# A change to a kernel

A Trainium2 kernel in Tile for eight cores. Each change is traced through the code before it is run; then its result is given, and at the end why.

## The reference

~~~python
import numpy as np
import jax
import jax.numpy as jnp
def _softmax(x, axis=-1):
    return jax.nn.softmax(x, axis=axis)
def _gelu(x):
    return jax.nn.gelu(x, approximate=True)
def _silu(x):
    return jax.nn.silu(x)
def _sigmoid(x):
    return jax.nn.sigmoid(x)
def _layernorm(x, axis=-1, eps=1e-05):
    m = jnp.mean(x, axis=axis, keepdims=True)
    v = jnp.var(x, axis=axis, keepdims=True)
    return (x - m) / jnp.sqrt(v + eps)
def _scatter_add(tgt, idx, src, axis=0):
    return tgt.at[idx].add(src)
def _segment_sum(src, seg, n):
    return jax.ops.segment_sum(src, seg, n)
kernel_name = 'mk_rec_standalone_d1_rec_r8_4ff927'
def setup_float32(seed: int=0):
    np.random.seed(seed)
    _w = jnp.asarray
    def _rec_inputs():
        import jax
        import jax.numpy as jnp
        _rk = jax.random.key(0)
        r_feature_emb = -0.000611745 + 1.00059 * jax.random.normal(jax.random.fold_in(_rk, 1), (512, 39, 64), jnp.float32)
        return r_feature_emb
    r_feature_emb = _rec_inputs()
    def _L0_rec_setup():
        import jax, jax.numpy as jnp
        import numpy as np
        B, F, D = (1024, 39, 64)
        UNITS = [64, 64, 64]
        key = jax.random.key(0)
        ks = jax.random.split(key, 16)
        inp = {'feature_emb': jax.random.normal(ks[0], (B, F, D), dtype=jnp.float32)}
        for i in range(3):
            inp[f'gw{i + 1}'] = jax.random.normal(ks[1 + i], (D, D), dtype=jnp.float32) * (1.0 / np.sqrt(D))
            inp[f'gb{i + 1}'] = jnp.zeros((D,), dtype=jnp.float32)
        m_prev = F
        for i, u in enumerate(UNITS):
            fan_in = F * m_prev
            inp[f'cw{i + 1}'] = jax.random.normal(ks[5 + i], (u, F, m_prev), dtype=jnp.float32) * (1.0 / np.sqrt(fan_in))
            inp[f'cb{i + 1}'] = jnp.zeros((u,), dtype=jnp.float32)
            m_prev = u
        inp['fcW'] = jax.random.normal(ks[9], (1, sum(UNITS)), dtype=jnp.float32) * (1.0 / np.sqrt(sum(UNITS)))
        inp['fcb'] = jnp.zeros((1,), dtype=jnp.float32)
        return inp
    _L0_rec_all = _L0_rec_setup()
    _L0_rec_in = {k: v for k, v in _L0_rec_all.items() if k in ('gw1', 'gb1', 'gw2', 'gb2', 'gw3', 'gb3', 'cw1', 'cb1', 'cw2', 'cb2', 'cw3', 'cb3', 'fcW', 'fcb')}
    del _L0_rec_all
    return {'r_feature_emb': r_feature_emb, 'L0_rec_gw1': _L0_rec_in['gw1'], 'L0_rec_gb1': _L0_rec_in['gb1'], 'L0_rec_gw2': _L0_rec_in['gw2'], 'L0_rec_gb2': _L0_rec_in['gb2'], 'L0_rec_gw3': _L0_rec_in['gw3'], 'L0_rec_gb3': _L0_rec_in['gb3'], 'L0_rec_cw1': _L0_rec_in['cw1'], 'L0_rec_cb1': _L0_rec_in['cb1'], 'L0_rec_cw2': _L0_rec_in['cw2'], 'L0_rec_cb2': _L0_rec_in['cb2'], 'L0_rec_cw3': _L0_rec_in['cw3'], 'L0_rec_cb3': _L0_rec_in['cb3'], 'L0_rec_fcW': _L0_rec_in['fcW'], 'L0_rec_fcb': _L0_rec_in['fcb']}
def reference_float32(r_feature_emb, L0_rec_gw1, L0_rec_gb1, L0_rec_gw2, L0_rec_gb2, L0_rec_gw3, L0_rec_gb3, L0_rec_cw1, L0_rec_cb1, L0_rec_cw2, L0_rec_cb2, L0_rec_cw3, L0_rec_cb3, L0_rec_fcW, L0_rec_fcb):
    import jax
    import jax.numpy as jnp
    def _L0_rec_ref(feature_emb, gw1, gb1, gw2, gb2, gw3, gb3, cw1, cb1, cw2, cb2, cw3, cb3, fcW, fcb):
        import jax, jax.numpy as jnp
        import numpy as np
        B, F, D = (1024, 39, 64)
        UNITS = [64, 64, 64]
        X0 = feature_emb
        X = X0
        layers = [(gw1, gb1, cw1, cb1), (gw2, gb2, cw2, cb2), (gw3, gb3, cw3, cb3)]
        pools = []
        for gw, gb, cw, cb in layers:
            H = jnp.einsum('bhd,de->bhe', X0, gw) + gb
            Xn = jnp.einsum('bhd,bmd,ohm->bod', H, X, cw) + cb[None, :, None]
            pools.append(Xn.sum(axis=-1))
            X = Xn
        rep = jnp.concatenate(pools, axis=-1)
        return rep @ fcW.T + fcb
    y = _L0_rec_ref(r_feature_emb, L0_rec_gw1, L0_rec_gb1, L0_rec_gw2, L0_rec_gb2, L0_rec_gw3, L0_rec_gb3, L0_rec_cw1, L0_rec_cb1, L0_rec_cw2, L0_rec_cb2, L0_rec_cw3, L0_rec_cb3, L0_rec_fcW, L0_rec_fcb)
    return y
_drawn_inputs = setup_float32
def setup_float32(seed=0):
    import zlib
    import numpy as np
    out = dict(_drawn_inputs(seed))
    spreads = {'L0_rec_gb1': (0.0, 0.1),
     'L0_rec_gb2': (0.0, 0.1),
     'L0_rec_gb3': (0.0, 0.1),
     'L0_rec_cb1': (0.0, 0.1),
     'L0_rec_cb2': (0.0, 0.1),
     'L0_rec_cb3': (0.0, 0.1)}
    factors = {}
    for name, (base, spread) in spreads.items():
        noise = np.random.default_rng([zlib.crc32(name.encode()), seed]).standard_normal(out[name].shape)
        drawn = base * np.exp(spread * noise) if base else spread * noise
        out[name] = jnp.asarray(drawn.astype(out[name].dtype))
    for name, factor in factors.items():
        out[name] = (out[name] * factor).astype(out[name].dtype)
    return out
def setup_inputs():
    return {k: jnp.asarray(v).astype(jnp.bfloat16) for k, v in setup_float32(0).items()}
def reference(**inputs):
    out = reference_float32(**{k: v.astype(jnp.float32) for k, v in inputs.items()})
    return jax.tree.map(lambda v: v.astype(jnp.bfloat16), out)
~~~

## The kernel

This version passes the check below. Parts that the changes do not touch are left out, as marked.

~~~python
from contextlib import ExitStack
import concourse.bass as bass
import concourse.tile as tile
from concourse import mybir
from concourse.masks import make_identity
BF = mybir.dt.bfloat16
F32 = mybir.dt.float32
AF = mybir.ActivationFunctionType
ALU = mybir.AluOpType
NT = 32
CT = 8
# ... lines 12 to 21 stand in the diff
class Plan:
    LAT = 0.12
    START = {"POOL": 0.58, "DVE": 0.19, "SP": 0.12}
    def __init__(self, slots):
        self.tasks = []
        self.by = {}
        self.slots = {k: list(range(n)) for k, n in slots.items()}
        self.users = {}
        self.kind = {}
        self.where = {}
    def add(self, name, eng, dur, deps=(), fn=None, key=0.0, alloc=(), uses=(), nbytes=None, alts=None):
        t = dict(alts=alts or {}, eng0=eng, name=name, eng=eng, dur=dur, deps=list(deps), fn=fn, key=key, alloc=list(alloc), nbytes=nbytes,
                 uses=list(uses), seq=len(self.tasks))
        assert name not in self.by, name
        self.tasks.append(t)
        self.by[name] = t
        for kind, buf in t["alloc"]:
            self.kind[buf] = kind
            self.users.setdefault(buf, set()).add(name)
        for buf in t["uses"]:
            self.users.setdefault(buf, set()).add(name)
    def run(self):
        fin, queues, free = {}, {}, dict(self.START)
# ... lines 45 to 56 left out
        while pending:
# ... lines 58 to 62 left out
            for e in list(queues):
# ... lines 64 to 67 left out
                for entry in q:
                    _, _, dur, t = entry
# ... lines 70 to 78 left out
                    for kind, _ in t["alloc"]:
                        need[kind] = need.get(kind, 0) + 1
                    if any(len(self.slots[k]) < n for k, n in need.items()):
                        continue
                    for kind, buf in t["alloc"]:
                        self.where[buf] = self.slots[kind].pop(0)
                    end = now + dur
                    t["eng"], t["dur"] = e, dur
# ... lines 87 to 93 stand in the diff
                        f = end + self.LAT
                    fin[t["name"]] = f
                    for buf in {b for _, b in t["alloc"]} | set(t["uses"]):
                        left[buf].discard(t["name"])
                        if not left[buf]:
                            last = max(fin[n] for n in self.users[buf])
                            release.append((last, self.kind[buf], self.where[buf]))
                            nxt.append(last)
# ... lines 102 to 117 left out
        for _, t in self.order:
            if t["fn"] is not None:
                t["fn"](t["eng"]) if t["alts"] else t["fn"]()
def kernel(tc, ins, outs):
    nc = tc.nc
    x = ins["r_feature_emb"]
    gw = [ins[f"L0_rec_gw{i}"] for i in (1, 2, 3)]
    gb = [ins[f"L0_rec_gb{i}"] for i in (1, 2, 3)]
    cw = [ins[f"L0_rec_cw{i}"] for i in (1, 2, 3)]
    cb = [ins[f"L0_rec_cb{i}"] for i in (1, 2, 3)]
    fcW, fcb = ins["L0_rec_fcW"], ins["L0_rec_fcb"]
    out = outs[0]
    with ExitStack() as es:
        es.enter_context(nc.allow_non_contiguous_dma(reason="small strided loads"))
        const = es.enter_context(tc.sbuf_pool(name="const", bufs=1))
# ... lines 133 to 181 stand in the diff
            return pools[P.kind[buf]][P.where[buf]]
        def PSV(buf, parts, shape, dt):
            t = small[:, 200:512] if P.kind[buf] == "Q" else banks[P.kind[buf]][P.where[buf]]
            n = 1
            for d in shape:
                n *= d
            v = t[0:parts, :] if dt == F32 else t[0:parts, :].bitcast(dt)
            v = v[:, 0:n]
            if len(shape) == 2:
                v = v.rearrange("p (a b) -> p a b", b=shape[1])
            return v
        def copy(eng, dst, src):
            (nc.scalar.copy if eng == "ACT" else nc.vector.tensor_copy)(dst, src)
# ... lines 195 to 309 stand in the diff
                nc.tensor.matmul(ps[:, q:q + 1], lhsT=cw3s[:, 2 * q:2 * q + 2, :].rearrange("p a b -> p (a b)"), rhs=fcs[:, 2:3], start=True, stop=True)
            nc.tensor.matmul(ps[0:64, 19:20], lhsT=cw3s[:, 38, :], rhs=fcs[:, 2:3], start=True, stop=True)
        def f_w3t():
            ps = PSV("w3p", 128, [20], F32)
            v = w3t[:].rearrange("p (q a) -> p q a", a=2)
# ... lines 315 to 343 stand in the diff
        def f_wcs():
            nc.scalar.copy(wc[:], small[0:40, 128:129])
# ... lines 346 to 353 stand in the diff
                nc.tensor.transpose(ps[:, t, :], B(src)[:, t, :], ident[:])
        gwd = lambda i: [f"wg{i}"]
        for c in range(NCH):
            g, q = c // 2 * 2, c % 2
            for i in (2, 1) if (1, c) in DMAH else (2,):
                k = (-5.95, -5.94, 1.1, 1.2)[c] + (0.05 if i == 1 else 0)
                hr, xh, b, hb = f"hr{i}{c}", f"xh{i}{c}", f"hw{i}{c}", f"hq{i}{c}"
                P.add(f"hqp{i}{c}", "PE", 0.2, [f"xc{c}"] + gwd(i), lambda i=i, c=c, hb=hb: f_hps(hb, i, c), k, [("Q", hb)])
                def f_hq(e, i=i, hb=hb, xh=xh):
                    dst, src = B(xh)[:, :, 0:39], PSV(hb, 128, [CT, 39], F32)
                    if e == "ACT":
                        nc.scalar.activation(dst, src, AF.Identity, bias=gbs[i][:])
                    else:
                        nc.vector.tensor_scalar(dst, src, gbs[i][:], None, ALU.add)
                P.add(f"hqe{i}{c}", "ACT", 0.45, [f"hqp{i}{c}", "mset3"], f_hq, -4, [("xh", xh)], uses=[hb], alts={"DVE": (0.45, 50)})
                P.add(f"hwp{i}{c}", "PE", 0.57, [f"hqe{i}{c}", "ident"], lambda b=b, xh=xh: f_hrow(b, xh), -4, [("S", b)], uses=[xh])
                def f_e(e, i=i, c=c, b=b, hr=hr):
                    copy(e, XM(1, c)[0:40, :] if i == 2 else B(hr)[:], PSV(b, 40, [CN], BF))
                P.add(f"h{i}e{c}", "ACT", 0.92, [f"hwp{i}{c}"], f_e, -4, [("hr", hr)] if i == 1 else [], uses=[b], alts={"DVE": (0.6, 50)})
                if i == 2:
# ... lines 374 to 423 stand in the diff
            h = HOP(c, 2) if (l, c) in DMAH else B(f"hsb{s}")[:]
            (nc.gpsimd if e == "POOL" else nc.vector).tensor_tensor(out=B(f"pp{s}{kg}")[:], in0=h, in1=XR(l, c)[:, kg, :], op=ALU.mult)
        todo = {}
        started = set()
        def f_C(s, items):
            l = STEPS[s][0]
            acc = PSV(f"acc{s}", 128, [CT, 64], F32)
# ... lines 431 to 439 stand in the diff
            copy(e, B(f"X1_{c}")[:], PSV(f"acc{s}", 128, [CT, 64], F32))
        def f_g(c):
            for t in range(CT):
                nc.tensor.matmul(small[:, c * CT + t:c * CT + t + 1], lhsT=XM(1, c)[0:40, t * 128:(t + 1) * 128],
                                 rhs=wc[:], start=True, stop=True)
        def f_pf(s, c):
            z = PSV(f"acc{s}", 128, [CT, 64], F32) if c == NCH - 1 else B(f"zs{c}")[:]
            nc.vector.tensor_tensor(out=B(f"pf{c}")[:], in0=z, in1=B(f"X1_{c}")[:], op=ALU.mult)
        def f_zs(s, c):
            nc.scalar.copy(B(f"zs{c}")[:], PSV(f"acc{s}", 128, [CT, 64], F32))
        def f_cs(c):
# ... lines 451 to 486 stand in the diff
                    n4 = 4 - k0
                    items = []
                    if k0:
                        if not dm:
                            P.add(f"hsb{s}", "ACT", 0.92, [f"T{s}2"], lambda s=s: f_hsb(s), s - 1.8, [("hsb", f"hsb{s}")], uses=[f"T{s}2"])
# ... lines 492 to 510 stand in the diff
            else:
                P.add(f"g{c}", "PE", 0.26, [f"h2e{c}", "wcs"], lambda c=c: f_g(c), s + 0.1)
                if c < NCH - 1:
                    P.add(f"zs{c}", "ACT", 0.5, cds, lambda s=s, c=c: f_zs(s, c), s, [("zs", f"zs{c}")], uses=[f"acc{s}"])
                    P.add(f"pf{c}", "DVE", 0.34, [f"zs{c}", f"X1_{c}"], lambda s=s, c=c: f_pf(s, c), s + 0.9, [("pf", f"pf{c}")], uses=[f"zs{c}", f"X1_{c}"])
                else:
                    P.add(f"pf{c}", "DVE", 0.63, cds + [f"X1_{c}"], lambda s=s, c=c: f_pf(s, c), s, [("pf", f"pf{c}")], uses=[f"acc{s}", f"X1_{c}"])
                P.add(f"cs{c}", "PE", 0.2, [f"pf{c}", "mset4"], lambda c=c: f_cs(c), s + 0.5, uses=[f"pf{c}"])
# ... lines 519 to 537 left out
        with tc.collective(replica_groups=[list(range(8))], shared_outs=[every[:]], sems=1) as cc:
            (recv,) = cc.sems
            cc.remote_dma_broadcast_einops(every[:], mine[:], remote_sem=recv, repeat="R p f -> S p R f")
            cc.wait_inc(recv, 16, acquire=[every[:]])
        nc.sync.dma_start(out=out[:, :].rearrange("n a -> (n a)").unsqueeze(0), in_=every[:].rearrange("p r f -> p (r f)"))
~~~

## The check

Each version is built for the chip and then run in the instruction-level simulator with its race detector on. The run must end, and the outputs must be finite and agree with the reference within bounds. A version can fail by a data race, a semaphore race, a deadlock, NaN or inf, wrong values, a read of memory that it has not written, or a refusal by the build. The simulator fills memory that was never written with NaN and refuses most reads of bytes that still belong to an earlier tile. Tile gives a tile its slot at its first write; tiles of one tag take their slots in the order in which the code first writes them, while other ready work may be reordered; a deadlock over slots is found when the kernel is built.

## Change 1, to the kernel above

~~~diff
--- before.py
+++ after.py
@@ -12,10 +12,10 @@
 NCH = NT // CT
 CN = CT * 128
 ROW = 39 * 64
-WARM = 40
+WARM = 20
 STEPS = [(0, 0, 4), (0, 1, 4), (0, 2, 4), (0, 3, 4), (1, 0, 4), (1, 1, 4), (1, 2, 4), (1, 3, 4)]
 NS = len(STEPS)
-DMAH = {(1, 0), (1, 1), (1, 2), (1, 3)}
+DMAH = {(1, 1), (1, 2), (1, 3)}
 SOF = {(l, c): s for s, (l, c, _) in enumerate(STEPS)}
 def input_shard_spec():
     return {"r_feature_emb": (("core_a", "core_b", "hbm"), None, None)}
@@ -87,7 +87,7 @@
                     free[e] = end
                     if t["nbytes"] is not None:
                         x0 = max(end + (0.65 if e == "SP" else 1.1), dma_free)
-                        dma_free = x0 + t["nbytes"] / 360e3
+                        dma_free = x0 + t["nbytes"] / 331e3
                         f = dma_free + 0.95
                         ring[e].append(f)
                     else:
@@ -133,49 +133,50 @@
         dram = es.enter_context(tc.tile_pool(name="dram", bufs=1, space=bass.MemoryType.DRAM))
         psp = es.enter_context(tc.psum_pool(name="psp", bufs=1))
         es.enter_context(tc.manual_schedule())
-        NB = dict(T=3, S=1, H=1, Q=1, acc=2, hp=4, hp2=2, hr=2, xh=2, pr=4, prs=5, pp=6, hsb=2, x1s=4, zs=2, pf=2)
+        NB = dict(T=3, S=1, H=1, Q=1, acc=2, hp=2, hr=2, xh=2, pr=4, pl=4, pp=6, hsb=2, x1s=4, zs=2, pf=2)
         P = Plan(NB)
         wg = [const.tile([128, 128], BF, name=f"wg{i}") for i in range(3)]
         gbs = [const.tile([128, 1], BF, name=f"gbs{i}") for i in range(3)]
         cw1s = const.tile([64, 39, 39], BF, name="cw1s")
-        cw1p = const.tile([64, 13, 120], BF, name="cw1p")
+        cw1p = const.tile([64, 14, 128], BF, name="cw1p")
         cw2s = const.tile([64, 39, 64], BF, name="cw2s")
         cw3s = const.tile([64, 39, 64], BF, name="cw3s")
-        cw2p = const.tile([64, 13, 120], BF, name="cw2p")
+        cw2p = const.tile([64, 14, 128], BF, name="cw2p")
         fcs = const.tile([64, 3], BF, name="fcs")
-        cbs = const.tile([64, 2], BF, name="cbs")
+        cbs = const.tile([64, 3], BF, name="cbs")
         fcbs = const.tile([1, 1], BF, name="fcbs")
         ident = const.tile([128, 128], BF, name="ident")
         blk = const.tile([128, 2], BF, name="blk")
         blkf = const.tile([128, 2], F32, name="blkf")
         xc = [const.tile([128, CT, 39], BF, name=f"xc{c}") for c in range(NCH)]
         groups = [(0, 0, 1), (0, 1, 1), (0, 2, 2), (1, 0, 2), (1, 2, 2)]
-        xrt = [[const.tile([120 if l else 121, 4, 2 * CN], BF, name=f"xr{l}_{u}") for u in range(2)] for l in range(2)]
-        xrg = {(l, c): xrt[l][c // 2][0:120, :, (c % 2) * CN:(c % 2 + n) * CN] for l, c, n in groups}
-        hop = {g: t for g, t in ((0, xrt[0][0]), (2, xrt[0][1])) if (1, g) in DMAH}
-        if len(hop) == 1:
-            hop = {2: xrt[0][0]}
-        hdg = {c: dram.tile([40, 2 * CN], BF, name=f"hd{c}") for c in hop}
+        xrt = [[const.tile([128, 4, 2 * CN], BF, name=f"xr{l}_{u}") for u in range(2)] for l in range(2)]
+        xrg = {(l, c): xrt[l][c // 2][:, :, (c % 2) * CN:(c % 2 + n) * CN] for l, c, n in groups}
+        HU = {1: (1, xrt[0][0][:, :, 0:CN], [0]), 2: (2, xrt[0][1], [2, 3])}
+        hdg = {g: dram.tile([40, n * CN], BF, name=f"hd{g}") for g, (n, _, _) in HU.items()}
+        unit = {g + q: (g, q) for g, (n, _, _) in HU.items() for q in range(n)}
         xd0 = dram.tile([40, NCH * CN], BF, name="xd0")
         xdg = {(l, c): xd0[:, c * CN:(c + n) * CN] if l == 0 else dram.tile([40, n * CN], BF, name=f"xd{l}_{c}")[:] for l, c, n in groups}
         gof = {(l, c + q): (l, c, q) for l, c, n in groups for q in range(n)}
-        xmt = [const.tile([121, NCH * CN], BF, name=f"xm{l}") for l in range(2)]
+        xmt = [const.tile([40, NCH * CN], BF, name=f"xm{l}") for l in range(2)]
+        xlo = [const.tile([64, NCH, CN // 2], BF, name=f"xlo{l}") for l in range(2)]
+        LOC = {c: n for n, c in enumerate(sorted(c for _, c in DMAH))}
+        hlo = const.tile([64, len(LOC), CN // 2], BF, name="hlo")
         def XM(l, c, n=1):
             return xmt[l][:, c * CN:(c + n) * CN]
         def XR(l, c):
             _, g, q = gof[l, c]
             return xrg[l, g][:, :, q * CN:(q + 1) * CN]
         def HOP(c, hg):
-            return hop[c // 2 * 2][0:121 if hg == 3 else 120, hg, (c % 2) * CN:(c % 2 + 1) * CN]
-        w = [const.tile([121, 13, 64], BF, name=f"w{l}") for l in range(2)]
-        ones = const.tile([32, 64], BF, name="ones")
-        oned = dram.tile([1, 2 * CN], BF, name="oned")
+            g, q = unit[c]
+            return hlo[:, LOC[c], :] if hg == 3 else HU[g][1][:, hg, q * CN:(q + 1) * CN]
+        w = [const.tile([128, 14, 64], BF, name=f"w{l}") for l in range(2)]
         w3t = const.tile([64, 40], BF, name="w3t")
         wc = const.tile([40, 1], BF, name="wc")
         kc = const.tile([1, 1], F32, name="kc")
         small = psp.tile([128, 512], F32, name="small")
-        shapes = dict(hp=([128, CT, 128], BF), hp2=([128, CT, 248], BF), pr=([120, 4, CN], BF), prs=([121, CN], BF), pp=([120, CN], BF),
-                      hsb=([120, CN], BF), x1s=([128, CT, 64], BF), zs=([128, CT, 64], BF), hr=([40, CN], BF), xh=([128, CT, 128], BF), pf=([128, CT, 64], BF))
+        shapes = dict(hp=([128, 4, CT, 128], BF), pr=([128, 4, CN], BF), pl=([64, CN // 2], BF), pp=([128, CN], BF),
+                      hsb=([128, CN], BF), x1s=([128, CT, 64], BF), zs=([128, CT, 64], BF), hr=([40, CN], BF), xh=([128, CT, 128], BF), pf=([128, CT, 64], BF))
         pools = {k: [const.tile(sh, dt, name=f"{k}{n}") for n in range(NB[k])] for k, (sh, dt) in shapes.items()}
         banks = {k: [psp.tile([128, 512], F32, name=f"ps{k}{n}") for n in range(NB[k])] for k in ("T", "S", "H", "acc")}
         def B(buf):
@@ -195,115 +196,132 @@
         issue = {"SP": nc.sync, "POOL": nc.gpsimd}
         def dma(name, q, dst, src, nbytes, key, deps=(), dur=0.56):
             P.add(name, q, dur if q == "SP" else 0.53, deps, lambda e=q: issue[e].dma_start(out=dst, in_=src), key, nbytes=nbytes,
-                  alts={"SP": (dur, key)} if q == "POOL" else {"POOL": (0.55, key if name[:4] == "br00" else key + 20)} if key < -6 else {})
+                  alts={} if name in ("xm00_0", "xd0") else {"SP": (dur, key)} if q == "POOL" else {"POOL": (0.55, key if name[:4] == "br00" else key + 20)} if key < -6 else {})
         nc.scalar.preload_act_table(AF.Identity)
         P.add("ident", "POOL", 0.5, (), lambda: make_identity(nc, ident[:]), -9.75)
         def x_rows(c, n, rows):
             return bass.AP(x, c * 2 * CT * ROW, [[64, rows], [ROW, n * 2 * CT], [1, 64]])
         def split(ap):
             return ap.rearrange("h (b d) -> h b d", d=64)
-        dma("xm00_0", "SP", split(XM(0, 0)[0:40]), x_rows(0, 1, 40), 82e3, -10.1)
-        dma("xd0", "SP", split(xdg[0, 0]), x_rows(0, 1, 40), 82e3, -10)
-        dma("xd1", "POOL", split(xdg[0, 1]), x_rows(1, 1, 40), 82e3, -9.7)
-        dma("xd2", "SP", split(xdg[0, 2])[0:39], x_rows(2, 2, 39), 164e3, -6.75)
+        dma("xm00_0", "SP", split(XM(0, 0)[0:40]), x_rows(0, 1, 40), 157e3, -10.1)
+        dma("xd0", "SP", split(xdg[0, 0]), x_rows(0, 1, 40), 157e3, -10)
+        dma("xd1", "POOL", split(xdg[0, 1]), x_rows(1, 1, 40), 157e3, -9.7)
+        dma("xd2", "SP", split(xdg[0, 2])[0:39], x_rows(2, 2, 39), 320e3, -6.75)
         dma("xd2r", "SP", split(xdg[0, 2])[39:40], bass.AP(x, 0, [[64, 1], [64, 4 * CT], [1, 64]]), 4e3, -6.74)
         for i, k in ((0, -9.8), (2, -7.5), (1, -7)):
             q = "POOL"
-            dma(f"gw{i}", q, wg[i][0:64, 0:64], gw[i][:, :], 8e3, k, ["mset"])
+            dma(f"gw{i}", q, wg[i][0:64, 0:64], gw[i][:, :], 16e3, k, ["mset"])
             dma(f"gb{i}", q, gbs[i][0:64, :], gb[i][:].unsqueeze(1), 1e3, k)
             def f_dup(i=i):
                 nc.vector.tensor_copy(wg[i][64:128, 64:128], wg[i][0:64, 0:64])
                 nc.vector.tensor_copy(gbs[i][64:128, :], gbs[i][0:64, :])
             P.add(f"wg{i}", "DVE", 0.16, [f"gw{i}", f"gb{i}"], f_dup, -15)
         dma("cw1", "SP", cw1s[:], cw[0][:, :, :], 195e3, -9.6)
-        dma("cw3", "SP", cw3s[:], cw[2][:, :, :], 320e3, -4.95)
-        dma("cw2", "SP", cw2s[:], cw[1][:, :, :], 320e3, -4.94)
-        dma("fc", "SP", fcs[:], fcW[:, :].rearrange("a (g o) -> o (a g)", g=3), 10e3, -4.96)
+        dma("cw3", "SP", cw3s[:], cw[2][:, :, :], 320e3, -5.65)
+        dma("cw2", "SP", cw2s[:], cw[1][:, :, :], 320e3, -5.64)
+        dma("fc", "SP", fcs[:], fcW[:, :].rearrange("a (g o) -> o (a g)", g=3), 10e3, -5.66)
         for i in (1, 2):
             dma(f"cb{i}", "SP", cbs[:, i - 1:i], cb[i][:].unsqueeze(1), 4e3, -1)
-        dma("w0b", "SP", w[0][120:121, 12, :], cb[0][:].unsqueeze(0), 1e3, -6.5, dur=0.38)
-        dma("w1b", "SP", w[1][120:121, 12, :], fcW[:, 0:64], 1e3, -1)
+        dma("cb0", "SP", cbs[:, 2:3], cb[0][:].unsqueeze(1), 4e3, -6.6)
         dma("fcb", "SP", fcbs[:], fcb[:].unsqueeze(0), 1e3, -1)
         def f_mset():
             for i in range(3):
                 nc.vector.memset(wg[i][0:64, 64:128], 0.0)
                 nc.vector.memset(wg[i][64:128, 0:64], 0.0)
-        def f_mset2():
-            for t in pools["hp2"]:
-                nc.vector.memset(t[:, :, 240:248], 0.0)
+        onec = const.tile([128, 1], BF, name="onec")
+        def fill(e, dst, one=False):
+            if e == "DVE":
+                nc.vector.memset(dst, 1.0 if one else 0.0)
+            else:
+                n = dst.shape[2]
+                src = onec[:].unsqueeze(1).to_broadcast([128, CT, n]) if one else warm[:, 0:n].unsqueeze(1).to_broadcast([128, CT, n])
+                nc.scalar.copy(dst, src)
+        def f_mset2(e):
             for t in pools["hp"]:
-                nc.vector.memset(t[:, :, 120:128], 0.0)
-                nc.vector.memset(t[:, :, 120:121], 1.0)
-        def f_mset3():
+                fill(e, t[:, 3].rearrange("p a b -> p (a b)")[:, 0:CT * 32].rearrange("p (u r) -> p u r", r=32)[:, :, 24:32], True)
+        def f_ones(e, t):
+            t = t.rearrange("p a n -> p (a n)")
+            if e == "DVE":
+                nc.vector.memset(t.bitcast(F32), 1.0019378662109375)
+            else:
+                nc.scalar.copy(t, onec[0:64, :].to_broadcast([64, t.shape[1]]))
+        def f_mset3(e):
             for t in pools["xh"]:
-                nc.vector.memset(t[:, :, 40:128], 0.0)
-                nc.vector.memset(t[:, :, 39:40], 1.0)
+                fill(e, t[:, :, 40:128])
+                fill(e, t[:, :, 39:40], True)
         def f_mset0():
-            nc.vector.memset(ones[:], 1.0)
+            nc.vector.memset(onec[:], 1.0)
         warm = const.tile([128, 512], BF, name="warm")
         P.add("mset0", "DVE", 0.27, (), lambda: nc.vector.memset(warm[:], 0.0), -30)
         P.add("mset1", "DVE", 0.1, ["mset0"], f_mset0, -25)
-        P.add("one", "SP", 0.38, ["mset1"], lambda: nc.sync.dma_start(out=oned[0, :].rearrange("(a b) -> a b", b=64), in_=ones[:]), -6.74, nbytes=4e3)
-        for l in range(2):
-            dma(f"one{l}", "SP", xmt[l][120:121, :].rearrange("p (a n) -> p a n", a=2), oned[:].unsqueeze(1).to_broadcast([1, 2, 2 * CN]),
-                4e3, -6.4 if l == 0 else -1, ["one"], dur=0.38)
         def f_warm():
             nc.tensor.matmul(PSV("warm", 128, [256], F32), lhsT=warm[:, 0:128], rhs=warm[:, 256:512], start=True, stop=True)
         for n in range(WARM):
             P.add(f"warm{n}", "PE", 0.215, ["mset0"] + (["warm0"] if n else []), f_warm, -40 + 0.01 * n if n == 0 else 1000 + n, [("acc", "warm")] if n == 0 else [], uses=["warm"] if n else [])
         def f_mset4():
-            nc.vector.memset(cw1p[:], 0.0)
             nc.vector.memset(blk[:], 0.0)
             nc.vector.memset(blk[0:64, 0:1], 1.0)
             nc.vector.memset(blk[64:128, 1:2], 1.0)
             nc.vector.tensor_copy(blkf[:], blk[:])
+        def f_mset5():
+            nc.vector.memset(cw1p[:, 0:12, 0:110].rearrange("o (g k) (i j) -> o g k i j", k=4, j=10)[:, :, 3, :, 9:10], 0.0)
+            nc.vector.memset(cw1p[:, 12:14, :], 0.0)
+            nc.vector.memset(cw2p[:, 12:14, :], 0.0)
+        for nm, t in (("mx0", xlo[0]), ("mx1", xlo[1]), ("mh", hlo)):
+            n = t[:].shape[1] * CN // 2
+            P.add(nm, "ACT", 0.22 + n / 1400, ["mset1"], lambda e, t=t: f_ones(e, t[:]), {"mx0": -15, "mx1": -14, "mh": -13}[nm], alts={"DVE": (0.06 + n / 1920, 50)})
         P.add("mset", "DVE", 0.35, ["mset0"], f_mset, -28)
-        P.add("mset2", "DVE", 0.75, ["mset0"], f_mset2, -18)
-        P.add("mset4", "DVE", 1.1, ["mset0"], f_mset4, -17)
-        P.add("mset3", "DVE", 0.8, ["mset0"], f_mset3, -16)
+        P.add("mset2", "ACT", 0.55, ["mset0", "mset1"], f_mset2, -18, alts={"DVE": (0.25, 50)})
+        P.add("mset5", "DVE", 0.4, ["mset0"], f_mset5, -17)
+        P.add("mset3", "ACT", 1.4, ["mset0", "mset1"], f_mset3, -16, alts={"DVE": (0.8, 50)})
+        P.add("mset4", "DVE", 0.4, ["mset0"], f_mset4, -3)
         def f_xT(c):
             ps = PSV(f"xT{c}", 128, [CT, 40], BF)
             for t in range(CT):
                 nc.tensor.transpose(ps[:, t, :], XM(0, c)[0:40, t * 128:(t + 1) * 128], ident[0:40, 0:40])
         for c in range(NCH):
-            P.add(f"xT{c}", "PE", 0.45, ["ident", ("xm00_0", "xm01_0", "xm02_0", "xm02_0")[c]], lambda c=c: f_xT(c), -10 if c == 0 else -2.6 + .1 * c, [("S", f"xT{c}")])
+            P.add(f"xT{c}", "PE", 0.35, ["ident", ("xm00_0", "xm01_0", "xm02_0", "xm02_0")[c]], lambda c=c: f_xT(c), -10 if c == 0 else -2.6 + .1 * c, [("S", f"xT{c}")])
             P.add(f"xc{c}", "ACT" if c else "DVE", 0.43 if c else 0.3, [f"xT{c}"], lambda e="DVE", c=c: copy(e, xc[c][:], PSV(f"xT{c}", 128, [CT, 40], BF)[:, :, 0:39]),
                   -10 + 2.3 * c, uses=[f"xT{c}"], alts={"DVE": (0.3, 50)} if c else {})
-        def bcast(l, c, n, key, queues="s" * 12):
+        def bcast(l, c, n, key, queues="s" * 13):
             deps = [f"xd{c}"] + ["xd2r"] * (c == 2) if l == 0 else [f"xsb{c + q}" for q in range(n)]
-            v = xdg[l, c].rearrange("(g j) n -> j g n", j=10)
             for i, q in enumerate(queues):
-                dma(f"br{l}{c}_{i}", "SP" if q == "s" else "POOL", xrg[l, c][i * 10:i * 10 + 10, :, :], v, 81920 * n, key + 0.001 * i, deps, dur=0.38)
+                nr, p0 = (10, 10 * i) if i < 11 else (9, 110 + 9 * (i - 11))
+                v = xdg[l, c][0:4 * nr].rearrange("(g j) n -> j g n", j=nr)
+                dma(f"br{l}{c}_{i}", "SP" if q == "s" else "POOL", xrg[l, c][p0:p0 + nr, :, :], v, 8192 * nr * n, key + 0.001 * i, deps, dur=0.38)
             if l == 0 and c:
                 dma(f"xm0{c}_0", "SP", XM(0, c, n)[0:40, :], xdg[0, c], 82e3 * n, -8.4 if c == 1 else -6, deps, dur=0.38)
-            if (l, c) == (0, 1):
-                return
-            if (l, c) == (0, 2):
-                deps, c, n, src, key = deps + ["xd1"], 1, 3, xd0[:, CN:], -5.9
-            else:
-                src = xdg[l, c]
-                key = -8.5 if l == 0 else key + 0.15
-            for q in range(1, 3):
-                dma(f"xm{l}{c}_{q}", "SP", XM(l, c, n)[q * 40:q * 40 + 40, :], src, 82e3 * n, key, deps, dur=0.38)
+            k = {0: -8.6, 1: -6.6, 2: -5.65}[c] if l == 0 else key + 0.05
+            xls = dram.tile([24, n * CN], BF, name=f"xls{l}{c}")
+            dma(f"sx{l}{c}", "SP", xls[:].rearrange("(s k) n -> s k n", k=4), xdg[l, c][36:40].unsqueeze(0).to_broadcast([6, 4, n * CN]), 49e3 * n, k, deps, dur=0.56)
+            for q in range(n):
+                for b in range(2):
+                    o = q * CN + b * CN // 2
+                    dma(f"xl{l}{c + q}_{b}", "SP", xlo[l][32 * b:32 * b + 24, c + q, :], xls[:, o:o + CN // 2], 25e3, k + 0.1 + 0.01 * q, [f"sx{l}{c}", f"mx{l}"], dur=0.38)
         for l, c, n in groups:
             if (l, c) == (0, 0):
-                bcast(l, c, n, -9.4, "spsspsspsspp")
+                bcast(l, c, n, -9.4, "spsspsspssppp")
             else:
-                bcast(l, c, n, {(0, 1): -6.7, (0, 2): -5.7}.get((l, c), -5 if c == 0 else 1.5), "sspssspssssp" if (l, c) == (0, 1) else "s" * 12)
+                bcast(l, c, n, {(0, 1): -6.7, (0, 2): -5.7}.get((l, c), -5 if c == 0 else 1.5), "sspssspsssspp" if (l, c) == (0, 1) else "s" * 13)
         def f_cw1p():
-            main = cw1p[:, 0:12, :].rearrange("o (k g) (i j) -> o g k i j", k=4, j=10)
+            main = cw1p[:, 0:12, 0:110].rearrange("o (g k) (i j) -> o k i g j", k=4, j=10)
             for kg in range(4):
                 nj = min(10, 39 - kg * 10)
-                nc.vector.tensor_copy(main[:, :, kg, :, 0:nj],
-                                      cw1s[:, 0:36, kg * 10:kg * 10 + nj].rearrange("o (g i) j -> o g i j", i=12))
-            nc.vector.tensor_copy(cw1p[:, 12, :].rearrange("o (i j) -> o i j", j=40)[:, :, 0:39], cw1s[:, 36:39, :])
+                nc.vector.tensor_copy(main[:, kg, :, :, 0:nj], cw1s[:, 0:33, kg * 10:kg * 10 + nj].rearrange("o (i g) j -> o i g j", g=3))
+            for i in (11, 12):
+                p0 = 110 + 9 * (i - 11)
+                nc.vector.tensor_copy(cw1p[:, 0:12, p0:p0 + 9].rearrange("o (g k) j -> o g k j", k=4),
+                                      cw1s[:, 3 * i:3 * i + 3, 0:36].rearrange("o g (k j) -> o g k j", j=9))
+            for b in range(2):
+                nc.vector.tensor_copy(cw1p[:, 12 + b, 32 * b:32 * b + 24].rearrange("o (s k) -> o s k", k=4)[:, :, 0:3], cw1s[:, 33:39, 36:39])
+                nc.vector.tensor_copy(cw1p[:, 12 + b, 32 * b + 24:32 * b + 25], cbs[:, 2:3])
         def f_w1T():
-            pw = PSV("w1T", 120, [13, 64], BF)
-            for q in range(13):
+            pw = PSV("w1T", 128, [14, 64], BF)
+            for q in range(14):
                 nc.tensor.transpose(pw[:, q, :], cw1p[:, q, :], ident[0:64, 0:64])
-        P.add("cw1p", "DVE", 0.8, ["cw1", "mset4", "xc0"], f_cw1p, -4)
+        P.add("cw1p", "DVE", 1.3, ["cw1", "mset5", "xc0", "cb0"], f_cw1p, -4)
         P.add("w1T", "PE", 0.86, ["cw1p", "ident", "hps0"], f_w1T, -3, [("S", "w1T")])
-        P.add("w1", "DVE", 0.5, ["w1T"], lambda: nc.vector.tensor_copy(w[0][0:120], PSV("w1T", 120, [13, 64], BF)), -3, uses=["w1T"])
+        P.add("w1", "DVE", 0.5, ["w1T"], lambda: nc.vector.tensor_copy(w[0][:], PSV("w1T", 128, [14, 64], BF)), -3, uses=["w1T"])
         def f_w3():
             ps = PSV("w3p", 128, [20], F32)
             for q in range(19):
@@ -315,29 +333,35 @@
             nc.vector.tensor_copy(v[:, :, 0], ps[0:64, 0:20])
             nc.vector.tensor_copy(v[:, 0:19, 1], ps[64:128, 0:19])
             nc.vector.tensor_copy(w3t[:, 39:40], fcs[:, 1:2])
-        P.add("w3", "PE", 0.65, ["cw3", "fc"], f_w3, -1, [("S", "w3p")])
+        P.add("w3", "PE", 0.65, ["cw3", "fc"], f_w3, -2.9, [("S", "w3p")])
         P.add("w3t", "DVE", 0.2, ["w3", "fc"], f_w3t, -4, uses=["w3p"])
+        VH = ((0, 12), (12, 12), (24, 9), (33, 6))
         def f_v(hg):
-            n = 12 if hg < 3 else 3
+            h0, n = VH[hg]
             ps = PSV(f"v{hg}", 64, [n, 40], F32)
             for i in range(n):
-                nc.tensor.matmul(ps[:, i, :], lhsT=cw2s[:, hg * 12 + i, :], rhs=w3t[:], start=True, stop=True)
+                nc.tensor.matmul(ps[:, i, :], lhsT=cw2s[:, h0 + i, :], rhs=w3t[:], start=True, stop=True)
         def f_vs(e, hg):
-            ps = PSV(f"v{hg}", 64, [12 if hg < 3 else 3, 40], F32)
+            h0, n = VH[hg]
             if hg < 3:
-                dst = cw2p[:, 0:12, :].rearrange("m (k g) (i j) -> m g k i j", k=4, j=10)[:, hg]
-                copy(e, dst, ps.rearrange("m i (k j) -> m k i j", j=10))
-            else:
-                copy(e, cw2p[:, 12, :].rearrange("m (i k) -> m i k", k=40), ps)
+                copy(e, cw2p[:, 0:12, h0 // 3 * 10:(h0 + n) // 3 * 10].rearrange("m s (i j) -> m i s j", j=10),
+                     PSV(f"v{hg}", 64, [n * 40], F32).rearrange("m (i s j) -> m i s j", s=12, j=10))
+                return
+            ps = PSV(f"v{hg}", 64, [n, 40], F32)
+            for i in range(2):
+                copy(e, cw2p[:, 0:12, 110 + 9 * i:119 + 9 * i].rearrange("m (g k) j -> m g k j", k=4), ps[:, 3 * i:3 * i + 3, 0:36].rearrange("m g (k j) -> m g k j", j=9))
+            for b in range(2):
+                copy(e, cw2p[:, 12 + b, 32 * b:32 * b + 24].rearrange("m (s k) -> m s k", k=4), ps[:, :, 36:40])
+                copy(e, cw2p[:, 12 + b, 32 * b + 24:32 * b + 25], fcs[:, 0:1])
         def f_w2T():
-            pw = PSV("w2T", 120, [13, 64], BF)
-            for q in range(13):
+            pw = PSV("w2T", 128, [14, 64], BF)
+            for q in range(14):
                 nc.tensor.transpose(pw[:, q, :], cw2p[:, q, :], ident[0:64, 0:64])
         for hg in range(4):
-            P.add(f"v{hg}", "PE", 0.4, ["w3t", "cw2"], lambda hg=hg: f_v(hg), 0.1, [("S", f"v{hg}")])
-            P.add(f"vs{hg}", "ACT", 0.52 if hg < 3 else 0.26, [f"v{hg}"], lambda e, hg=hg: f_vs(e, hg), -4, uses=[f"v{hg}"], alts={"DVE": (0.6 if hg < 3 else 0.25, 50)})
-        P.add("w2T", "PE", 0.86, [f"vs{hg}" for hg in range(4)], f_w2T, 1.5, [("S", "w2T")])
-        P.add("w1l", "DVE", 0.5, ["w2T"], lambda: nc.vector.tensor_copy(w[1][0:120], PSV("w2T", 120, [13, 64], BF)), -4, uses=["w2T"])
+            P.add(f"v{hg}", "PE", 0.4, ["w3t", "cw2"], lambda hg=hg: f_v(hg), -2.8, [("S", f"v{hg}")])
+            P.add(f"vs{hg}", "ACT", 0.55 if hg < 3 else 1.4, [f"v{hg}"] + ["mset5"], lambda e, hg=hg: f_vs(e, hg), -4, uses=[f"v{hg}"], alts={"DVE": (0.6 if hg < 3 else 0.8, 50)})
+        P.add("w2T", "PE", 0.86, [f"vs{hg}" for hg in range(4)], f_w2T, -2.7, [("S", "w2T")])
+        P.add("w1l", "DVE", 0.5, ["w2T"], lambda: nc.vector.tensor_copy(w[1][:], PSV("w2T", 128, [14, 64], BF)), -4, uses=["w2T"])
         def f_wc():
             nc.tensor.matmul(small[0:40, 128:129], lhsT=w3t[:], rhs=cbs[:, 0:1], start=True, stop=True)
             nc.tensor.matmul(small[0:1, 130:131], lhsT=cbs[:, 1:2], rhs=fcs[:, 2:3], start=True, stop=True)
@@ -346,8 +370,8 @@
             nc.scalar.activation(kc[:], small[0:1, 130:131], AF.Identity, bias=fcbs[:], scale=64.0)
         P.add("wc", "PE", 0.15, ["w3t", "cb1", "cb2", "fc"], f_wc, 1)
         P.add("wcs", "ACT", 0.35, ["wc", "fcb"], f_wcs, 2)
-        def f_hps(buf, i, c):
-            nc.tensor.matmul(PSV(buf, 128, [CT, 39], F32), lhsT=wg[i][:], rhs=xc[c][:], start=True, stop=True)
+        def f_hps(buf, i, c, halves=False):
+            nc.tensor.matmul(PSV(buf, 128, [CT, 39], F32), lhsT=wg[i][:], rhs=xc[c][:].rearrange("p (b t) h -> p t b h", b=2) if halves else xc[c][:], start=True, stop=True)
         def f_hrow(buf, src):
             ps = PSV(buf, 128, [CT, 128], BF)
             for t in range(CT):
@@ -374,50 +398,68 @@
                     dma(f"xsb{c}", "SP", xdg[1, g][:, q * CN:(q + 1) * CN], XM(1, c)[0:40, :], 82e3, k, [f"h2e{c}"], dur=0.38)
                 else:
                     P.add(f"hsd{c}", "SP", 0.38, [f"h1e{c}"],
-                          lambda g=g, q=q, hr=hr: nc.sync.dma_start(out=hdg[g][:, q * CN:(q + 1) * CN], in_=B(hr)[:]), k, uses=[hr], nbytes=82e3)
-        for g in hop:
-            a = 0 if hop[g] is xrt[0][0] else 2
-            deps = [f"hsd{g}", f"hsd{g + 1}"]
-            prev = [f"P{SOF[0, c]}{hg}" for c in (a, a + 1) for hg in (0, 1, 3)] + [f"Q{SOF[0, c]}{kg}" for c in (a, a + 1) for kg in range(4)]
-            dma(f"oneh{g}", "SP", hop[g][120:121, 3, :], oned[:], 4e3, -4.7 if g == 0 else 1.7, ["one"] + prev, dur=0.38)
+                          lambda u=unit[c], hr=hr: nc.sync.dma_start(out=hdg[u[0]][:, u[1] * CN:(u[1] + 1) * CN], in_=B(hr)[:]), k, uses=[hr], nbytes=82e3)
+        for g, (n, hop, old) in HU.items():
+            deps = [f"hsd{g + q}" for q in range(n)]
+            prev = [f"P{SOF[0, c]}{hg}" for c in old for hg in (0, 1, 3)] + [f"Q{SOF[0, c]}{kg}" for c in old for kg in range(4)]
             deps += prev
-            v = hdg[g][0:36].rearrange("(g i) n -> i g n", i=12)
-            k = -4.9 if g == 0 else 1.6
-            for i in range(12):
-                dma(f"hb{g}_{i}", "SP", hop[g][i * 10:i * 10 + 10, 0:3, :], v[i].unsqueeze(0).to_broadcast([10, 3, 2 * CN]), 123e3, k + .001 * i, deps, dur=0.38)
-            for i in range(3):
-                dma(f"hb{g}_{12 + i}", "SP", hop[g][i * 40:i * 40 + 40, 3, :], hdg[g][36 + i:37 + i].to_broadcast([40, 2 * CN]), 164e3, k + .1, deps, dur=0.38)
-        PIECES = {"a": (0, 24, 10, "hp2"), "b": (24, 12, 10, "hp"), "c": (36, 3, 40, "hp"), "x": (0, 12, 10, "hp"), "y": (12, 12, 10, "hp")}
+            k = -4.9 if g < 2 else 1.6
+            for i in range(13):
+                nr, p0 = (10, 10 * i) if i < 11 else (9, 110 + 9 * (i - 11))
+                dma(f"hb{g}_{i}", "SP", hop[p0:p0 + nr, 0:3, :], hdg[g][3 * i:3 * i + 3].unsqueeze(0).to_broadcast([nr, 3, n * CN]), 6150 * nr * n, k + .001 * i, deps, dur=0.38)
+            hls = dram.tile([24, n * CN], BF, name=f"hls{g}")
+            dma(f"sh{g}", "SP", hls[:].rearrange("(s k) n -> s k n", k=4), hdg[g][33:39].unsqueeze(1).to_broadcast([6, 4, n * CN]), 49e3 * n, k, [f"hsd{g + q}" for q in range(n)], dur=0.56)
+            for q in range(n):
+                for b in range(2):
+                    o = q * CN + b * CN // 2
+                    dma(f"hl{g + q}_{b}", "SP", hlo[32 * b:32 * b + 24, LOC[g + q], :], hls[:, o:o + CN // 2], 25e3, k + .1, [f"sh{g}", "mh"], dur=0.38)
+        def HP(s):
+            return B(f"hp{s}")
         def f_rep(s, pc, eng):
             i = STEPS[s][0]
-            lo, n, copies, _ = PIECES[pc]
             ps = PSV("hpsx" if pc == "x" else f"hps{s}", 128, [CT, 39], F32)
-            dst = B(f"hp{s}{pc}")[:, :, 0:n * copies].rearrange("p t (i j) -> p t i j", j=copies)
-            src = ps[:, :, lo:lo + n].unsqueeze(3).to_broadcast([128, CT, n, copies])
-            if eng == "DVE":
-                nc.vector.tensor_scalar(dst, src, gbs[i][:], None, ALU.add)
+            hp = HP(s)
+            todo = []
+            if pc == "s":
+                for q in (11, 12):
+                    p0 = 110 + 9 * (q - 11)
+                    todo.append((hp[:, 0:3, :, p0:p0 + 9], ps[:, :, 3 * q:3 * q + 3].rearrange("p u g -> p g u").unsqueeze(3).to_broadcast([128, 3, CT, 9])))
+            elif pc == "l":
+                lo = hp[:, 3].rearrange("p a b -> p (a b)")[:, 0:CT * 32].rearrange("p (u r) -> p u r", r=32)[:, :, 0:24]
+                todo.append((lo.rearrange("p u (s k) -> p u s k", k=4), ps[:, :, 33:39].unsqueeze(3).to_broadcast([128, CT, 6, 4])))
             else:
-                nc.scalar.activation(dst, src, AF.Identity, bias=gbs[i][:])
-        def f_T(s, hg, pc):
+                g = 0 if pc == "x" else int(pc)
+                todo.append((hp[:, g, :, 0:110].rearrange("p u (i j) -> p u i j", j=10),
+                             ps[:, :, 0:33].rearrange("p u (i g) -> p u i g", g=3)[:, :, :, g].unsqueeze(3).to_broadcast([128, CT, 11, 10])))
+            for dst, src in todo:
+                if eng == "DVE":
+                    nc.vector.tensor_scalar(dst, src, gbs[i][:], None, ALU.add)
+                else:
+                    nc.scalar.activation(dst, src, AF.Identity, bias=gbs[i][:])
+        def f_T(s, hg):
+            hp = HP(s)
+            if hg == 3:
+                ps = PSV(f"T{s}{hg}", 64, [4, 128], BF)
+                lo = hp[:, 3].rearrange("p a b -> p (a b)")
+                for t in range(4):
+                    nc.tensor.transpose(ps[:, t, :], lo[:, t * 64:t * 64 + 64], ident[:])
+                return
             ps = PSV(f"T{s}{hg}", 128, [CT, 128], BF)
-            o = 120 if pc == "a" and hg == 1 else 0
-            src = B(f"hp{s}{pc}")[:, :, o:o + 128]
-            for t in range(CT):
-                nc.tensor.transpose(ps[:, t, :], src[:, t, :], ident[:])
+            for u in range(CT):
+                nc.tensor.transpose(ps[:, (u % 2) * 4 + u // 2, :], hp[:, hg, u, :], ident[:])
         def f_hsb(s):
-            nc.scalar.copy(B(f"hsb{s}")[:], PSV(f"T{s}2", 120, [CN], BF))
+            nc.scalar.copy(B(f"hsb{s}")[:], PSV(f"T{s}2", 128, [CN], BF))
         def H(s, hg):
             l, c, _ = STEPS[s]
-            return HOP(c, hg) if (l, c) in DMAH else PSV(f"T{s}{hg}", 121 if hg == 3 else 120, [CN], BF)
+            return HOP(c, hg) if (l, c) in DMAH else PSV(f"T{s}{hg}", 64 if hg == 3 else 128, [CN // 2 if hg == 3 else CN], BF)
         def f_prod(s, hg, k0):
             l, c, _ = STEPS[s]
             if hg == 3:
-                nc.vector.tensor_tensor(out=B(f"pr{s}3")[:], in0=H(s, 3), in1=XM(l, c), op=ALU.mult)
+                nc.vector.tensor_tensor(out=B(f"pr{s}3")[:], in0=H(s, 3), in1=xlo[l][:, c, :], op=ALU.mult)
                 return
             n = 4 - k0
             o = B(f"pr{s}{hg}")
-            o = o[:].unsqueeze(1) if n == 1 and P.kind[f"pr{s}{hg}"] == "prs" else o[:, 0:n, :]
-            nc.vector.tensor_tensor(out=o[0:120], in0=H(s, hg).unsqueeze(1).to_broadcast([120, n, CN]),
+            nc.vector.tensor_tensor(out=o[:, 0:n, :], in0=H(s, hg).unsqueeze(1).to_broadcast([128, n, CN]),
                                     in1=XR(l, c)[:, k0:4, :], op=ALU.mult)
         def f_pool(e, s, kg):
             l, c, _ = STEPS[s]
@@ -431,9 +473,12 @@
             todo[s] -= 1
             for t in range(CT):
                 for n, (buf, k, slot) in enumerate(items):
-                    K = 121 if slot == 12 else 120
-                    src = B(buf)[0:K, t * 128:(t + 1) * 128] if k is None else B(buf)[0:K, k, t * 128:(t + 1) * 128]
-                    nc.tensor.matmul(acc[:, t, :], lhsT=src, rhs=w[l][0:K, slot, :], start=s not in started,
+                    if slot == 12:
+                        src, wt = B(buf)[:, (t % 4) * 128:(t % 4) * 128 + 128], w[l][0:64, 12 + t // 4, :]
+                    else:
+                        src = B(buf)[:, t * 128:(t + 1) * 128] if k is None else B(buf)[:, k, t * 128:(t + 1) * 128]
+                        wt = w[l][:, slot, :]
+                    nc.tensor.matmul(acc[:, t, :], lhsT=src, rhs=wt, start=s not in started,
                                      stop=todo[s] == 0 and n == len(items) - 1, skip_group_check=True)
                     started.add(s)
         def f_x1(e, s, c):
@@ -451,36 +496,34 @@
             csv = small[:, 64:96].rearrange("p (a t) -> p a t", a=2)
             for tp in range(CT // 2):
                 nc.tensor.matmul(csv[:, :, c * (CT // 2) + tp], lhsT=B(f"pf{c}")[:, 2 * tp:2 * tp + 2, :], rhs=blk[:], start=True, stop=True)
-        P.add("hpsx", "PE", 0.2, ["xc0"] + gwd(0), lambda: f_hps("hpsx", 0, 0), -7, [("Q", "hpsx")])
+        P.add("hpsx", "PE", 0.2, ["xc0"] + gwd(0), lambda: f_hps("hpsx", 0, 0, True), -7, [("Q", "hpsx")])
         for s, (l, c, npool) in enumerate(STEPS):
             i = l
             dm = (l, c) in DMAH
             if not dm:
-                P.add(f"hps{s}", "PE", 0.2, [f"xc{c}"] + gwd(i), lambda s=s, i=i, c=c: f_hps(f"hps{s}", i, c), s - 2.2, [("H", f"hps{s}")])
+                P.add(f"hps{s}", "PE", 0.2, [f"xc{c}"] + gwd(i), lambda s=s, i=i, c=c: f_hps(f"hps{s}", i, c, True), s - 2.2, [("H", f"hps{s}")])
             seq = (2, 0, 1, 3) if npool else (0, 1, 2, 3)
-            bc = [f"br{l}{gof[l, c][1]}_{j}" for j in range(12)]
-            if s == 0:
-                pieces = [("b", "ACT", 0.96), ("x", "DVE", 1.15), ("y", "ACT", 0.96), ("c", "ACT", 0.96)]
-                src_of = {2: "b", 0: "x", 1: "y", 3: "c"}
-            elif dm:
-                pieces, src_of = [], {}
-                bc += [f"hb{c // 2 * 2}_{j}" for j in range(15)]
+            bc = [f"br{l}{gof[l, c][1]}_{j}" for j in range(13)]
+            if dm:
+                bc += [f"hb{unit[c][0]}_{j}" for j in range(13)]
             else:
-                pieces = [("b", "ACT", 0.96), ("a", "ACT", 1.77), ("c", "ACT", 0.96)]
-                src_of = {2: "b", 0: "a", 1: "a", 3: "c"}
-            for n, (pc, eng, dur) in enumerate(pieces):
-                P.add(f"rep{s}{pc}", eng, dur, ["hpsx" if pc == "x" else f"hps{s}", "mset2"], lambda s=s, pc=pc, eng=eng: f_rep(s, pc, eng),
-                      s - 1.3 + 0.05 * n if s else -8 + 0.05 * n, [(PIECES[pc][3], f"hp{s}{pc}")], uses=["hpsx" if pc == "x" else f"hps{s}"])
+                P.add(f"hpa{s}", "ACT", 0.0, ["hpsx" if s == 0 else f"hps{s}", "mset2"], None, s - 1.31 if s else -8.1, [("hp", f"hp{s}")])
+                for n, (pc, dur) in enumerate([("2", 0.87), ("s", 0.72), ("x" if s == 0 else "0", 0.87), ("1", 0.87), ("l", 0.36)]):
+                    eng = "DVE" if pc == "x" else "ACT"
+                    ps = "hpsx" if pc == "x" else f"hps{s}"
+                    P.add(f"rep{s}{pc}", eng, 1.0 if pc == "x" else dur, [ps, f"hpa{s}"], lambda s=s, pc=pc, eng=eng: f_rep(s, pc, eng),
+                          s - 1.3 + 0.05 * n if s else -8 + 0.05 * n, uses=[f"hp{s}", ps])
             cds = []
             for n, hg in enumerate(seq):
                 k = 0.05 * n
                 td, tu = ([], []) if dm else ([f"T{s}{hg}"], [f"T{s}{hg}"])
                 if not dm:
-                    pc = src_of[hg]
-                    P.add(f"T{s}{hg}", "PE", 0.57, [f"rep{s}{pc}", "ident"], lambda s=s, hg=hg, pc=pc: f_T(s, hg, pc), s - 1.6 + k, [("T", f"T{s}{hg}")],
-                          uses=[f"hp{s}{pc}"])
+                    src = ["l"] if hg == 3 else ["s", "x" if s == 0 and hg == 0 else str(hg)]
+                    P.add(f"T{s}{hg}", "PE", 0.3 if hg == 3 else 0.57, [f"rep{s}{pc}" for pc in src] + ["ident"], lambda s=s, hg=hg: f_T(s, hg), s - 1.6 + k, [("T", f"T{s}{hg}")],
+                          uses=[f"hp{s}"])
                 if hg == 3:
-                    P.add(f"P{s}3", "DVE", 0.62, td + (bc if dm else []) + [f"xm{l}{gof[l, c][1] if l else min(c, 1)}_{q}" for q in (1, 2)] + [f"xm0{gof[0, c][1]}_0"] * (l == 0) + [f"one{l}"] + ([f"oneh{c // 2 * 2}"] if dm else []), lambda s=s: f_prod(s, 3, 0), s + k, [("prs", f"pr{s}3")], uses=tu)
+                    lo = [f"xl{l}{c}_{b}" for b in range(2)] + ([f"hl{c}_{b}" for b in range(2)] if dm else [])
+                    P.add(f"P{s}3", "DVE", 0.34, td + lo, lambda s=s: f_prod(s, 3, 0), s + k, [("pl", f"pr{s}3")], uses=tu)
                     items = [(f"pr{s}3", None, 12)]
                 else:
                     k0 = npool if hg == 2 else 0
@@ -492,19 +535,19 @@
                         for kg in range(k0):
                             P.add(f"Q{s}{kg}", "POOL", 2.08, ([] if dm else [f"hsb{s}"]) + bc, lambda e, s=s, kg=kg: f_pool(e, s, kg), s + 0.01 * kg,
                                   [("pp", f"pp{s}{kg}")], uses=[] if dm else [f"hsb{s}"], alts={"DVE": (0.62, s + 0.4 - 0.01 * kg)})
-                            P.add(f"CQ{s}{kg}", "PE", 0.29, [f"Q{s}{kg}", f"acc{s}"], lambda s=s, kg=kg: f_C(s, [(f"pp{s}{kg}", None, kg * 3 + 2)]),
+                            P.add(f"CQ{s}{kg}", "PE", 0.29, [f"Q{s}{kg}", f"acc{s}"], lambda s=s, kg=kg: f_C(s, [(f"pp{s}{kg}", None, 8 + kg)]),
                                   s + 0.3, uses=[f"pp{s}{kg}", f"acc{s}"])
                             cds.append(f"CQ{s}{kg}")
                     if n4:
                         P.add(f"P{s}{hg}", "DVE", 0.05 + 0.55 * n4, td + bc, lambda s=s, hg=hg, k0=k0: f_prod(s, hg, k0), s + k,
-                              [("prs" if n4 == 1 else "pr", f"pr{s}{hg}")], uses=tu)
-                        items = [(f"pr{s}{hg}", None if n4 == 1 else q, (k0 + q) * 3 + hg) for q in range(n4)]
+                              [("pr", f"pr{s}{hg}")], uses=tu)
+                        items = [(f"pr{s}{hg}", q, hg * 4 + k0 + q) for q in range(n4)]
                 if items:
                     P.add(f"C{s}{hg}", "PE", 0.036 * 8 * len(items), [f"P{s}{hg}", f"acc{s}"], lambda s=s, items=items: f_C(s, items), s + 0.2 + k,
                           uses=[items[0][0], f"acc{s}"])
                     cds.append(f"C{s}{hg}")
             todo[s] = len(cds)
-            wd = ["w1", "w0b"] if l == 0 else ["w1l", "w1b"]
+            wd = ["w1"] if l == 0 else ["w1l"]
             P.add(f"acc{s}", "PE", 0.0, wd + ([f"P{s}{seq[1]}"] if dm else [f"T{s}{seq[1]}"]), None, s - 0.5, [("acc", f"acc{s}")])
             if l == 0:
                 P.add(f"X1_{c}", "ACT", 0.5, cds, lambda e, s=s, c=c: f_x1(e, s, c), s - 1.4, [("x1s", f"X1_{c}")], uses=[f"acc{s}"], alts={"DVE": (0.6, 50)})
~~~

### Trace

1. Hunks, in order.
 - Constants: `WARM` 40 to 20. `DMAH` loses (1,0), so step 4 builds its H through PE transposes. The bandwidth estimate in `Plan` changes.
 - Tiles: the product layout grows from 120 to 128 partitions. `cw1p`, `cw2p` and `w` get 14 slots. `xlo`, `hlo` and tag `pl` are new; `hp2`, `prs`, `ones` and `oned` go. `hp` becomes [128,4,8,128] with 2 slots. `HU` and `unit` replace `hop`.
 - Loads and fills: `cb0` replaces `w0b`; `w1b` and the `one*` DMAs go. New fills are `mx0`, `mx1`, `mh` and `mset5`; `onec` is new.
 - Broadcasts: 13 DMAs per group, plus `sx` and `xl`.
 - Weight packing: `f_cw1p`, `f_vs`, `VH` and the 14 transposes.
 - `f_hps` gets `halves`; `hb`, `sh` and `hl` serve the DMA-made H; `f_rep`, `f_T`, `f_prod` and `f_C` are reindexed.
 - Step loop: `hpa`, five reps, new slots and dependencies.

2. Space. Large tiles: weights, `ident` and `xc` 23714 bytes; `xrt` 65536; `xmt` 16384; `xlo` 8192; `hlo` 3072; `w` 3584; `warm` 1024. Pools: 16384+32768+4096+12288+4096+4096+2048+2048+4096+4096 = 86016. The sum is 207522 against about 212992 usable, as the Trainium skill gives 224 KiB less 16 KiB of scratch. Small padded tiles add about half a KiB. `mine` and `every` are allocated out of view; 512 outputs need about 2 KiB at most. It fits with a few KiB left. PSUM is 3+1+1+2 banks plus `small`, which is 8, unchanged.

3. Do the X rows and weights agree? For i < 11, partition 10i+j of plane k gets X row 10k+j. For i = 11 and 12, `p0` is 110 and 119 with nr = 9, so the row is 9k+j; the last ends at 128. Heads are 3i+g in slot 4g+k. `f_cw1p` writes `main[:, kg, :, :, 0:nj]` from `(i g) j`, i < 11. It fills columns 110 to 127 from heads 33 to 38 with m = 9k+j. For kg = 3, nj = 9, and `f_mset5` zeroes j = 9. Both queue strings hold 13 letters ("sspssspsssspp" is 2+1+3+1+4+2), so `br01_12` exists.

4. What remains is heads 33 to 38 with m = 36 to 39: 24 rows, s*4+k. `sx` broadcasts `xdg[36:40]` six times, giving X[36+k]; `sh` gives H[33+s] in the same order. Weight slots 12+b hold these at 32b..32b+23, with k = 3 zero for layer 0 after `f_mset5`. Column 32b+24 holds the bias, from `cbs[:, 2:3]` after `cb0`, a listed dependency of `cw1p`. All other columns are zero.

5. Is the half split consistent? `xc` viewed as `p (b t) h -> p t b h` makes u = 2t+b carry tile 4b+t. `f_T` writes position (u%2)*4+u//2: u=0 to 0, u=1 to 4, u=7 to 7, hence tile order. For hg 3, `lo[:, t*64:t*64+64]` holds u=2t on partitions 0..31 and u=2t+1 on 32..63. `xlo` half b takes columns b*512 onward, so column block t is tile 4b+t. `f_C` takes block t%4 and slot 12+t//4: t=0 gives 0 and 12; t=5 gives 1 and 13. The other half meets zero weights.

6. Are rows 24..31 of each half written? `mset2` puts ones into `hp[:,3]` at r = 24..31 of all 8 u, in both slots, and `rep..l` writes only 0..23, so they survive reuse. `mx0`, `mx1` and `mh` fill whole tiles before `xl` and `hl` overwrite 24 rows, by dependency. The DVE form stores fp32 1.0019378662109375, which is 0x3F803F80, two bf16 ones. The product at row 24 is 1 times the bias, once per tile. No NaN reaches the matmul.

7. Is every column of `hp` planes 0..2 written before `f_T`? The rep for g writes 0..109; "s" writes 110..118 and 119..127 for planes 0:3. T depends on both. Only the first 256 values of plane 3 are read. Closed.

8. Layer 1 weights. `VH` covers 12+12+9+6 = 39 heads. For vs0 to vs2, flat index i*120+(4g+k)*10+j matches `(i s j)` with s=12, and the destinations are 0:40, 40:80 and 80:110. vs3 fills 110..127 from 0:36 and leftovers from 36:40, and `fcs[:, 0:1]` takes the place of `w1b`. Each `vs` waits on `mset5`. The transposes need 14*64 = 896 bf16, within one 2 KiB bank.

9. DMA-made H. Unit 1 overwrites planes 0..2 of `xr0_0` columns 0:CN and unit 2 planes 0..2 of `xr0_1`. The `prev` names are P with 0, 1, 3 and Q0..3 of steps 0, 2 and 3; with npool 4 all exist. P..3 no longer reads those tiles, a harmless extra edge. `hb` sends heads 3i..3i+2 to partitions p0. Dropping (1,0) leaves `h1e0` and `hsd0` uncreated; unit 1 asks only for `hsd1`, unit 2 for `hsd2` and `hsd3`. Closed.

10. Operand legality. The one unusual form is `rhs=xc[c][:].rearrange(...)`, free dims 4,2,39, against an output of 8,39. Counts are both 312 and steps are expressible. `f_cs` likewise gives `lhsT` a two-axis free part. Whether the builder compares shapes axis by axis is not shown. The product for hg 3 has at most one PSUM input, 64 partitions starting at 0 on every operand. GpSimd touches only SBUF. ACT fills use broadcast SBUF sources.

11. Could slots deadlock? `hpa` takes one of two `hp` slots after `hps`; the reps and four T tasks release it. T releases through `hsb` or P. `warm` frees its acc slot after 20 matmuls. S users are each freed by one copy. No holder waits for a second slot of its own kind. `mset4` moved later, but `cs` names it. The planner's left-out lines cannot be checked.

12. Weighing: layout, bias, ones rows and reuse all close, and no unordered access appears since Tile orders accesses. The riskiest new access is the read of rows 24..31 in the 64-partition product, closed by `f_mset2` and `f_ones`. The remaining doubt is the builder's view of the four-axis `rhs`. The forecast is a pass.

Verdict before the run: it passes the check (chance of passing: 80 in 100).

### Result

The version passed the check.

## Why change 1 passed

A near version gave wrong values:

~~~text
AssertionError: relative error 2.916698e+00 > 2e-2
assert 2.916698049633823 < 0.02
~~~

From that version to this one:

~~~diff
--- before.py
+++ after.py
@@ -243,5 +243,5 @@
             t = t.rearrange("p a n -> p (a n)")
             if e == "DVE":
-                nc.vector.memset(t.bitcast(F32), 1.00196075439453125)
+                nc.vector.memset(t.bitcast(F32), 1.0019378662109375)
             else:
                 nc.scalar.copy(t, onec[0:64, :].to_broadcast([64, t.shape[1]]))
~~~

The easiest place to break is the ones row of the small product. For hg 3, `f_prod` multiplies H by `xlo[l][:, c, :]`. Row 24 of each half meets the weight column filled from `cbs[:, 2:3]` (layer 0) or `fcs[:, 0:1]` (layer 1), so that product has to be exactly 1. Rows 25 to 31 meet zero weights.

Where `f_ones` runs on DVE, the line `nc.vector.memset(t.bitcast(F32), 1.0019378662109375)` writes two bf16 values per fp32 word. Its fraction is 16256/8388608, so the word is 0x3F803F80, and both halves are 1.0.

The near version's 1.00196075439453125 has fraction 16448/8388608, giving 0x3F804040. One half is 1.0; the other, 0x4040, is 3.0. Every second column of row 24 then adds three times its constant term (the bias in layer 0, the `fcs[:, 0:1]` weights in layer 1). In the layer 1 steps that use `hlo`, the factor is nine if both tiles were filled that way. All values stay finite and written, so the run ends in "relative error 2.916698e+00 > 2e-2".

The ACT form copies `onec` and never uses the constant, so at least one of `mx0`, `mx1` and `mh` went to DVE. Which ones is not shown, because the planner's choice is left out. The deciding rule is the fp32 and bf16 bit layout, applied to the code's own bitcast.

On a chip. No chip run of this version is shown, and a pass in the simulator leaves that open.

The trace in hindsight. Step 6 decided it: it expanded the constant to "0x3F803F80, two bf16 ones", and 16256/8388608 confirms that. Two asides are loose, and neither bears on the result. Step 9 says that P..3 "no longer" reads the `xrt` tiles, but in the layer 0 steps it read `XM` and a PSUM tile before the change too, so that extra edge is old. Step 11 says that S users are freed by "one copy", but it is one task each: `f_w3t` and `f_vs(3)` make several copies out of PSUM. The other steps hold. Recounted: 23714 and 86016 bytes, the 207522 total, 13 queue letters, the 39 heads of `VH`, 896 transposed values and the u-to-tile map.

The pass settles step 10's doubt about the rearranged `rhs` and step 11's about slots, as far as build and simulator go. Step 2 guessed the sizes of `mine` and `every`, and step 11 leaned on planner lines that are left out.

To carry over. When a memset fills bf16 data through an fp32 bitcast, expand the constant to its 32 bits and check both halves, then find which weight each filled row meets.
